# A change to a kernel

A Trainium2 kernel in raw Bass. Each change is traced through the code before it is run; then its result is given, and at the end why.

## The inputs

From the reference program:

~~~python
kernel_name = 'mk_adj_ffn_d2_adj_r2_04e87b'
~~~

The reference program's inputs, by name, type and shape:

~~~text
x: float32 [8, 1024, 128]
adj: int32 [8, 1024, 1024]
L0_gnn_W: float32 [128, 128]
L0_gnn_a: float32 [256, 1]
L0_ffn_gamma: float32 [128]
L0_ffn_beta: float32 [128]
L0_ffn_Wr: float32 [128, 8]
L0_ffn_br: float32 [8]
L0_ffn_W1: float32 [8, 128, 256]
L0_ffn_b1: float32 [8, 256]
L0_ffn_W2: float32 [8, 256, 128]
L0_ffn_b2: float32 [8, 128]
L1_gnn_W: float32 [128, 128]
L1_gnn_a: float32 [32]
L1_ffn_Wr: float32 [128, 8]
L1_ffn_br: float32 [8]
L1_ffn_ln_g: float32 [8, 128]
L1_ffn_ln_b: float32 [8, 128]
L1_ffn_W1: float32 [8, 128, 512]
L1_ffn_b1: float32 [8, 512]
L1_ffn_W2: float32 [8, 512, 128]
L1_ffn_b2: float32 [8, 128]
~~~

## The kernel

This version passes the check below. Parts that the changes do not touch are left out, as marked.

~~~python
import concourse.bass as bass
from concourse import mybir
from contextlib import ExitStack
P = 128
B, N, D = 8, 1024, 128
NT = N // P
HALF = N // 2
EPS = 1e-5
FP32, FP32R, BF16 = mybir.dt.float32, mybir.dt.float32r, mybir.dt.bfloat16
FP8, I32, U32 = mybir.dt.float8e4, mybir.dt.int32, mybir.dt.uint32
ALU = mybir.AluOpType
ACT = mybir.ActivationFunctionType
AX = mybir.AxisListType
def wait(eng, s, v):
    if not isinstance(v, int) or v > 0:
        eng.wait_ge(s, v)
# ... lines 17 to 35 left out
TB = 512
NB = B * N * 2 // TB + 7
# ... lines 38 to 41 left out
E = 8
NR = 12
EXW = 256 // P + 2 + D
# ... lines 45 to 47 left out
def router(nc, sb, sem, K, L, px, Wr, br, W1, b1, W2, b2, gamma, beta, RB, ex=None, padt=None, G=None):
    last = L == 1
    H = W1.shape[2]
    HB = H // P
    EX = HB + 2 + D
    x_sb, ident, tab = K["x"], K["ident"], K["tab"]
    rows_d, ex_d = K["xs_dram"], K["ex_dram"][L]
    S = lambda n: sem(f"r{L}_{n}")
    T = lambda n, s, d: sb(f"r{L}_{n}", s, d)
# ... lines 57 to 60 left out
    if ex is None:
        ex = T("ex", [P, E, EX], FP32)
        padt = T("padt", [P, 4, RW], FP32)
        G = T("G", [P, 2, NB, E - 1], FP32)
# ... lines 65 to 97 left out
    blk, blki = T("blk", [P, NB], FP32), T("blki", [P, NB], I32)
# ... lines 99 to 101 left out
    tb = T("tb", [P, 3, NB], FP32)
    lgp = px[0][:, 0:NT * E].rearrange("p (t e) -> p t e", e=E)
    pfx = px[1][:, 0:(NT + 1) * E].rearrange("p (t e) -> p t e", e=E)
    s_w, s_ex, s_exd, s_c, s_k, s_kd = S("w"), S("ex"), S("exd"), S("c"), S("k"), S("kd")
    s_wrg, s_bw, s_brp, s_br = S("wrg"), S("bw"), S("brp"), S("br")
    s_st, s_mv, s_v, s_vr, s_pwi, s_rs, s_nb = S("st"), S("mv"), S("v"), S("vr"), S("pwi"), S("rs"), S("nb")
    s_xl, s_dup, s_xp0, s_XTf, s_lg, s_lgr, s_lgu = S("xl"), S("dup"), S("xp0"), S("XTf"), S("lg"), S("lgr"), S("lgu")
    s_r, s_dif, s_e, s_oh, s_pp, s_pf = S("r"), S("dif"), S("e"), S("oh"), S("pp"), S("pf")
    s_meta, s_pos, s_t, s_tab, s_pad = S("meta"), S("pos"), S("t"), S("tab"), S("pad")
    s_sc = [S(f"sc{i}") for i in range(RB)]
    class R:
        pass
    def sp_setup(sp):
        sp.dma_start(wr[:, :], Wr).then_inc(s_w, 16)
        sp.dma_start(brb[:, :], br.rearrange("(o e) -> o e", o=1).to_broadcast([P, E])).then_inc(s_w, 16)
        with nc.allow_non_contiguous_dma(reason="small"):
            if not last:
                sp.dma_start(gam[:, :], gamma.rearrange("(d o) -> d o", o=1)).then_inc(s_w, 16)
                sp.dma_start(bet[:, :], beta.rearrange("(d o) -> d o", o=1)).then_inc(s_w, 16)
            for k in range(HB):
                sp.dma_start(ex[:, :, k:k + 1], b1.rearrange("e (k p) -> p e k", p=P)[:, :, k:k + 1]).then_inc(s_ex, 16)
            for v, col in ((gamma, HB), (beta, HB + 1)):
                if last:
                    sp.dma_start(ex[:, :, col:col + 1], v.rearrange("e (d o) -> d e o", o=1)).then_inc(s_ex, 16)
                else:
                    sp.dma_start(ex[:, :, col:col + 1], v.rearrange("(d e o) -> d e o", e=1, o=1).to_broadcast([P, E, 1])).then_inc(s_ex, 16)
            sp.dma_start(ex[:, :, HB + 2:EX], b2.rearrange("(o e) d -> o e d", o=1).to_broadcast([P, E, D])).then_inc(s_ex, 16)
    def sp_params(sp):
        sp.wait_ge(s_ex, 16 * (HB + 3))
        sp.dma_start(ex_d.rearrange("e p w -> p e w"), ex[:, :, :]).then_inc(s_exd, 16)
    def sp_pads(sp):
# ... lines 133 to 135 left out
        for e in range(E):
            first = sp.value_load(runi[0:1, e:e + 1], min_val=0, max_val=DUMMY)
            sp.dma_start(rows_d[bass.ds(first, TB), :].rearrange("(p r) w -> p r w", r=4), padt[:, :, :]).then_inc(s_pad, 16)
# ... lines 139 to 142 left out
    def pool_setup(pool):
        pool.iota(iotai[:, :], pattern=[[1, 16]], base=0, channel_multiplier=0).then_inc(s_c, 1)
        pool.iota(blki[:, :], pattern=[[1, NB]], base=0, channel_multiplier=0).then_inc(s_c, 1)
# ... lines 146 to 164 left out
    def pool_scatter(pool, c, k):
# ... lines 166 to 169 left out
        for t in range(NT):
            pool.indirect_dma_start(rows_d, bass.IndirectOffsetOnAxis(ap=pos[:, c % 2, k, t:t + 1], axis=0),
                                    row[:, c % RB, k, t, :], None, bounds_check=ROWS - 1, oob_is_err=False).then_inc(s_sc[c % RB], 16)
    def dve_setup(dve):
# ... lines 174 to 182 left out
        if last:
            dve.wait_ge(s_w, 32)
            dve.tensor_copy(wrg[:, :], wr[:, :]).then_inc(s_wrg, 1)
        else:
            dve.wait_ge(s_w, 64)
            dve.tensor_scalar(wrg[:, :], wr[:, :], gam[:, :], None, ALU.mult).then_inc(s_wrg, 1)
            dve.tensor_copy(betw[:, :], bet[:, :].to_broadcast([P, P])).then_inc(s_bw, 1)
        dve.wait_ge(s_k, 8)
    def dve_biases(dve):
        if not last:
# ... lines 193 to 216 left out
    def dve_choose(dve, c):
        r0 = c * NR
        io = iota[:, :].unsqueeze(1).to_broadcast([P, NT, E])
        wide = lambda a: a.unsqueeze(2).to_broadcast([P, NT, E])
        biases = brb[:, :].unsqueeze(1).to_broadcast([P, NT, E])
        dve.wait_ge(s_lgr, c + 1)
        if last:
# ... lines 224 to 247 left out
        dve.tensor_tensor(wgt[:, 0, :], top[:, 1, :], top[:, 0, :], ALU.subtract).then_inc(s_dif, 1)
        wait(dve, s_pp, c)
        dve.tensor_tensor(ohb[:, 0:NT, :], oh[:, 0, :, :], oh[:, 1, :, :], ALU.add).then_inc(s_oh, 1)
    def dve_place(dve, c):
# ... lines 252 to 264 left out
        dve.tensor_tensor(pall[:, :, :], pfs[:, 0:NT, :], run[:, :].unsqueeze(1).to_broadcast([P, NT, E]), ALU.add).then_inc(s_t, 1)
# ... lines 266 to 274 left out
    def dve_table(dve):
# ... lines 276 to 279 left out
        dve.tensor_tensor(cnt[:, :], run[:, :], run0[:, :], ALU.subtract).then_inc(s_t, 1)
        dve.tensor_copy(runi[:, :], run[:, :]).then_inc(s_t, 1)
        dve.wait_ge(s_t, t0 + 2)
        dve.tensor_tensor(over[:, :, :], cnt[:, :].unsqueeze(2).to_broadcast([P, E, 16]), m512[:, :].unsqueeze(1).to_broadcast([P, E, 16]), ALU.is_gt).then_inc(s_t, 1)
# ... lines 284 to 286 left out
        dve.tensor_tensor(cum[:, :, :], tri[:, :, :], nbk[:, :].unsqueeze(1).to_broadcast([P, E, E]), ALU.mult).then_inc(s_t, 1)
# ... lines 288 to 290 left out
        dve.tensor_tensor(G[:, 0, :, :], blk[:, :].unsqueeze(2).to_broadcast([P, NB, E - 1]), cbi[:, 0:E - 1].unsqueeze(1).to_broadcast([P, NB, E - 1]), ALU.is_ge).then_inc(s_t, 1)
        dve.tensor_tensor(tb[:, 2, :], blk[:, :], cbi[:, E - 1:E].to_broadcast([P, NB]), ALU.is_ge).then_inc(s_t, 1)
        dve.wait_ge(s_t, t0 + 8)
        dve.tensor_tensor(G[:, 1, :, :], G[:, 0, :, :], nbk[:, 0:E - 1].unsqueeze(1).to_broadcast([P, NB, E - 1]), ALU.mult).then_inc(s_t, 1)
# ... lines 295 to 297 left out
        dve.tensor_copy(tab[:, 0, :], tb[:, 0, :]).then_inc(s_t, 1)
# ... lines 299 to 307 left out
        dve.tensor_scalar(tab[:, 1, :], tb[:, 0, :], float(DUMMY), None, ALU.min).then_inc(s_tab, 1)
    def pe_setup(pe):
        if not last:
# ... lines 311 to 314 left out
    def pe_transpose(pe, c, g):
# ... lines 316 to 318 left out
        else:
            wait(pe, s_pf, c)
            if c == 0 and not last:
# ... lines 322 to 330 left out
    def pe_prefix(pe, c):
        pe.wait_ge(s_oh, 2 * c + 2)
        pe.matmul(px[1][:, 0:(NT + 1) * E], upper[:, :], ohb[:, :, :], start=True, stop=False)
        for t in range(NT):
            ins = pe.matmul(px[1][:, (t + 1) * E:(NT + 1) * E], ones[:, :], ohb[:, t, :].unsqueeze(1).to_broadcast([P, NT - t, E]), start=False, stop=(t == NT - 1))
        ins.then_inc(s_pp, 1)
    def act_normalise(act, c):
# ... lines 338 to 340 left out
        for t in range(NT):
            ins = act.activation(row[:, q, 0, t, 0:D], x_sb[:, c * NT + t, :], ACT.Identity, scale=pwo[:, v, 0, t:t + 1], bias=nb[:, v, t:t + 1])
            if t % 4 == 3:
                ins.then_inc(s_xl, 1)
    def act_copy(act, c):
        q = c % RB
        act.wait_ge(s_xl, c * 2 + 2)
        act.activation(row[:, q, 1, :, 0:D], row[:, q, 0, :, 0:D], ACT.Copy).then_inc(s_dup, 1)
    def act_evacuate(act, c, g):
        act.wait_ge(s_xp0, c * 2 + g + 1)
        wait(act, s_lg, c)
        act.activation(XTf[:, g * 512:(g + 1) * 512], px[g][:, :], ACT.Copy).then_inc(s_XTf, 1)
    def act_logits(act, c):
        act.wait_ge(s_lg, c + 1)
        wait(act, s_lgu, c)
        act.activation(lgr[:, :, :], lgp[:, :, :], ACT.Copy).then_inc(s_lgr, 1)
    def act_prefix(act, c):
        act.wait_ge(s_pp, c + 1)
        wait(act, s_t, 5 * (c - 1) + 4)
        act.activation(pfs[:, :, :], pfx[:, :, :], ACT.Copy).then_inc(s_pf, 1)
    R.sp_setup, R.sp_params, R.sp_pads = sp_setup, sp_params, sp_pads
    R.pool_setup, R.pool_roots, R.pool_gate, R.pool_scatter = pool_setup, pool_roots, pool_gate, pool_scatter
    R.dve_setup, R.dve_biases, R.dve_statistics, R.dve_shift, R.dve_choose, R.dve_place, R.dve_table = dve_setup, dve_biases, dve_statistics, dve_shift, dve_choose, dve_place, dve_table
    R.pe_setup, R.pe_transpose, R.pe_logits, R.pe_prefix = pe_setup, pe_transpose, pe_logits, pe_prefix
    R.act_normalise, R.act_copy, R.act_evacuate, R.act_logits, R.act_prefix = act_normalise, act_copy, act_evacuate, act_logits, act_prefix
    R.s_k, R.s_br, R.s_lgr, R.s_exd = s_k, s_br, s_lgr, s_exd
    return R
def phase_route(nc, sb, pb, sem, K, L, Wr, br, W1, b1, W2, b2, gamma, beta):
    px = [pb(f"r{L}_px{i}", [P, 512], FP32) for i in range(2)]
    R = router(nc, sb, sem, K, L, px, Wr, br, W1, b1, W2, b2, gamma, beta, 3)
    with nc.Block() as block:
        @block.sync
        def _(sp):
            R.sp_setup(sp)
            R.sp_params(sp)
            R.sp_pads(sp)
        @block.gpsimd
        def _(pool):
            R.pool_setup(pool)
            R.pool_roots(pool, 0)
            for c in range(B):
                if c + 1 < B:
                    R.pool_roots(pool, c + 1)
                if c:
                    R.pool_scatter(pool, c - 1, 0)
                    R.pool_scatter(pool, c - 1, 1)
                R.pool_gate(pool, c)
            R.pool_scatter(pool, B - 1, 0)
            R.pool_scatter(pool, B - 1, 1)
        @block.vector
        def _(dve):
            R.dve_setup(dve)
            R.dve_biases(dve)
            R.dve_statistics(dve, 0)
            R.dve_shift(dve, 0)
            for c in range(B):
                if c + 1 < B:
                    R.dve_statistics(dve, c + 1)
                R.dve_choose(dve, c)
                if c + 1 < B:
                    R.dve_shift(dve, c + 1)
                R.dve_place(dve, c)
            R.dve_table(dve)
        @block.tensor
        def _(pe):
            R.pe_setup(pe)
            for c in range(B):
                R.pe_transpose(pe, c, 0)
                R.pe_transpose(pe, c, 1)
                R.pe_logits(pe, c)
                R.pe_prefix(pe, c)
        @block.scalar
        def _(act):
            act.wait_ge(R.s_k, 2)
            for c in range(B):
                R.act_normalise(act, c)
                R.act_evacuate(act, c, 0)
                R.act_evacuate(act, c, 1)
                R.act_copy(act, c)
                R.act_logits(act, c)
                R.act_prefix(act, c)
def phase_blocks(nc, sb, pb, sem, K, L, Wr, br, W1, b1, W2, b2, gamma, beta):
    H = W1.shape[2]
    HB = H // P
    EX = HB + 2 + D
    NM = NB * HB
    AHEAD, SKEW, GS, XB, WB, YB, TR = 2, 2, 4, 8, 5, 3, 3
    last = L == 1
    x_sb, ident, tab = K["x"], K["ident"], K["tab"]
# ... lines 430 to 438 stand in the diff
    XTh, XTl = T("XTh", [P, TR, TB], FP32R), T("XTl", [P, TR, TB], FP32R)
    g = T("g", [P, GS, TB], FP32)
    yt = T("yt", [P, 2, 4, D], FP32)
    ys = T("ys", [P, YB, 4, D], FP32)
    yb = T("yb", [P, 2, NT, 2, D], FP32)
    hps = [pb(f"f{L}_hps{i}", [P, TB], FP32) for i in range(4)]
    ops = [pb(f"f{L}_ops{i}", [P, 4, D], FP32) for i in range(2)]
    xps = [pb(f"f{L}_xps{i}", [P, TB], FP32) for i in range(2)]
    s_X = [S(f"X{i}") for i in range(XB)]
    s_W = [S(f"W{i}") for i in range(WB)]
    s_xp, s_XT, s_XTl, s_wh, s_wl = S("xp"), S("XT"), S("XTl"), S("wh"), S("wl")
    s_h, s_g, s_y, s_yt, s_ysc = S("h"), S("g"), S("y"), S("yt"), S("ysc")
# ... lines 451 to 471 stand in the diff
            for b in range(B):
                wait(sp, s_add, 2 * (b - 1))
                sp.dma_start(yb[:, b % 2, :, :, :], y_d[b * N:(b + 1) * N, :, :].rearrange("(t p) k d -> p t k d", p=P)).then_inc(s_yl[b % 2], 16)
                if last and b:
                    sp.wait_ge(s_add, 2 * b)
                    sp.dma_start(K["out"][:, (b - 1) * NT:b * NT, :], x_sb[:, (b - 1) * NT:b * NT, :]).then_inc(s_out, 16)
            if last:
                sp.wait_ge(s_add, 2 * B)
                sp.dma_start(K["out"][:, (B - 1) * NT:B * NT, :], x_sb[:, (B - 1) * NT:B * NT, :]).then_inc(s_out, 16)
                sp.wait_ge(s_out, 16 * B)
        @block.gpsimd
        def _(pool):
            for i in range(NB):
                pool.wait_ge(s_ysc, i + 1)
                for r in range(4):
                    pool.indirect_dma_start(y_d.rearrange("n k d -> (n k) d"), bass.IndirectOffsetOnAxis(ap=Xb[:, i % XB, r, D:D + 1].bitcast(U32), axis=0),
                                            ys[:, i % YB, r, :], None, bounds_check=2 * B * N - 1, oob_is_err=False).then_inc(s_ys[i % YB], 16)
        @block.vector
        def _(dve):
            def split_x(i):
                dve.wait_ge(s_XT, 2 * i + 2)
                wait(dve, s_h, (i - TR + 1) * HB)
# ... lines 494 to 503 stand in the diff
                wait(dve, s_ys[i % YB], 64 * (i // YB))
                dve.tensor_tensor(ys[:, i % YB, :, :], yt[:, i % 2, :, :], Xb[:, i % XB, :, D + 1:D + 2].to_broadcast([P, 4, D]), ALU.mult).then_inc(s_ysc, 1)
            for i in range(AHEAD):
                split_w(i)
# ... lines 508 to 517 stand in the diff
                xb = x_sb[:, b * NT:(b + 1) * NT, :]
                dve.tensor_tensor(xb, xb, yb[:, b % 2, :, 0, :], ALU.add).then_inc(s_add, 1)
                dve.wait_ge(s_add, 2 * b + 1)
                dve.tensor_tensor(xb, xb, yb[:, b % 2, :, 1, :], ALU.add).then_inc(s_add, 1)
        @block.tensor
        def _(pe):
            def transpose_block(i):
                pe.wait_ge(s_X[i % XB], 16 * (i // XB + 1))
                wait(pe, s_XT, 2 * (i - 1))
                for r in range(4):
                    ins = pe.transpose(xps[i % 2][:, r * P:(r + 1) * P], Xb[:, i % XB, r, 0:D], ident[:, :])
                ins.then_inc(s_xp, 1)
            def hidden(m):
                i, k = m // HB, m % HB
                t, sl = i % TR, slice(k * P, (k + 1) * P)
                if k == 0:
                    pe.wait_ge(s_wl, i + 1)
                    pe.wait_ge(s_XTl, i + 1)
                wait(pe, s_g, m - 3)
                pe.matmul(hps[m % 4][:, :], w1h[:, t, sl], XTh[:, t, :], start=True, stop=False)
                pe.matmul(hps[m % 4][:, :], w1h[:, t, sl], XTl[:, t, :], start=False, stop=False)
                pe.matmul(hps[m % 4][:, :], w1l[:, t, sl], XTh[:, t, :], start=False, stop=True).then_inc(s_h, 1)
            def outputs(m):
                i, k = m // HB, m % HB
# ... lines 542 to 549 stand in the diff
            for m in range(NM + SKEW):
                if m < NM:
                    hidden(m)
                    if m % HB == 0 and m // HB + AHEAD < NB:
                        transpose_block(m // HB + AHEAD)
                if m >= SKEW:
                    outputs(m - SKEW)
        @block.scalar
# ... lines 558 to 573 stand in the diff
            for m in range(NM):
# ... lines 575 to 585 stand in the diff
    clip = sb("clip", [P, NT, N], BF16)
    mask0 = sb("mask0", [P, 2, NT, N], FP8)
    mask1 = sb("mask1", [P, 2, NT, HALF], FP8)
    xl = sb("xl", [P, NT, D], FP32)
    xT = sb("xT", [P, N], FP32)
    V = sb("V", [P, 2, NT, D + 1], FP32)
    Pt = sb("Pt", [P, 2, NT, HALF], FP32)
    u = sb("u", [P, 2, N], FP32)
    stats = sb("stats", [P, NT, 6], FP32)
    mv = sb("mv", [P, NT, 2], FP32)
    rstd = sb("rstd", [P, NT, 1], FP32)
    powc = sb("powc", [P, NT, 1], FP32)
    dcol = sb("dcol", [P, NT], FP32)
    dmax = sb("dmax", [P, 2], FP32)
    ndmax = sb("ndmax", [P, 1], FP32)
    F = sb("F", [P, 2, NT], FP32)
    Wext = sb("Wext", [P, D + 2], FP32)
    WT = sb("WT", [P, D], FP32)
    a2 = sb("a2", [P, 2], FP32)
    Wsrc = sb("Wsrc", [P, P], FP32)
    hsum = sb("hsum", [P, 2, D], FP32)
    lone = sb("lone", [P, NT], FP32)
    den = sb("den", [P, NT], FP32)
    rden = sb("rden", [P, NT], FP32)
    lr = sb("lr", [P, 2, NT], FP32)
    att = sb("att", [P, 2, NT, D], FP32)
    neg = sb("neg", [P, NT, D], FP32)
    ident, identb = K["ident"], K["identb"]
    ones = sb("ones", [P, P], FP32)
    adjT = [pb(f"adjT{i}", [P, NT, P], BF16) for i in range(2)]
    sbc = [pb(f"sbc{i}", [P, HALF], FP32) for i in range(2)]
    misc = pb("misc", [P, 512], FP32)
    HG = [(0, 3), (3, 3), (6, 2)]
    out = [pb(f"attout{i}", [P, 512], FP32) for i in range(3)]
    CE = D + 2
    scratch = raw[:, :, :].rearrange("p t j -> p (t j)").bitcast(FP32)
    R = router(nc, sb, sem, K, 0, sbc, *layer, RB=2,
               ex=att[:, :, :, :].rearrange("p s t d -> p (s t d)")[:, 0:E * EXW].rearrange("p (e w) -> p e w", w=EXW),
               padt=scratch[:, 0:4 * RW].rearrange("p (r w) -> p r w", w=RW),
               G=scratch[:, N:N + 2 * NB * (E - 1)].rearrange("p (k n e) -> p k n e", k=2, e=E - 1))
    s_x0, s_xr, s_w = sem("g0_x0"), sem("g0_xr"), sem("g0_w")
    s_raw = [sem(f"g0_raw{i}") for i in range(NT)]
    s_clip = sem("g0_clip")
    s_adjT = [sem(f"g0_adjT{i}") for i in range(2)]
    s_mask = sem("g0_mask")
    s_mst = [sem(f"g0_mst{i}") for i in range(2)]
    s_stat, s_m, s_var, s_rstd, s_xl = sem("g0_stat"), sem("g0_m"), sem("g0_var"), sem("g0_rstd"), sem("g0_xl")
    s_xp, s_xT = sem("g0_xp"), sem("g0_xT")
    s_hp, s_V = sem("g0_hp"), sem("g0_V")
    s_sbc, s_u, s_F = sem("g0_sbc"), sem("g0_u"), sem("g0_F")
    s_dm, s_dM, s_nd = sem("g0_dm"), sem("g0_dM"), sem("g0_nd")
    s_hs, s_hsum = sem("g0_hs"), sem("g0_hsum")
    s_Pt = [sem(f"g0_Pt{i}") for i in range(2)]
    s_out, s_den, s_rd, s_att, s_full = sem("g0_out"), sem("g0_den"), sem("g0_rd"), sem("g0_att"), sem("g0_full")
    s_neg, s_e, s_up = sem("g0_neg"), sem("g0_e"), sem("g0_up")
    s_setup, s_wt, s_dv = sem("g0_setup"), sem("g0_wt"), sem("g0_dv")
    x_v = x_dram.rearrange("b (t p) d -> p (b t) d", p=P)
    adj_v = adj.rearrange("b (t p) j -> b t p j", p=P)
    with nc.Block() as block:
        @block.sync
        def _(sp):
            def load(c):
                for t in range(NT):
                    wait(sp, s_clip, (c - 1) * NT + t + 1)
                    sp.dma_start(raw[:, t, :], adj_v[bass.ds(c, 1), t, :, :].rearrange("o p j -> (o p) j")).then_inc(s_raw[t], 16)
            sp.dma_start(x_sb[:, 0:NT, :], x_v[:, 0:NT, :]).then_inc(s_x0, 16)
            sp.dma_start(Wext[:, 0:D], W).then_inc(s_w, 16)
            sp.dma_start(a2[:, 0:1], a[0:D, :]).then_inc(s_w, 16)
            sp.dma_start(a2[:, 1:2], a[D:2 * D, :]).then_inc(s_w, 16)
            load(0)
            sp.dma_start(x_sb[:, NT:B * NT, :], x_v[:, NT:B * NT, :]).then_inc(s_xr, 16)
            R.sp_setup(sp)
            def step(b):
                if b < B - 2:
                    load(b + 2)
                if b == -1:
                    R.sp_params(sp)
                for hf in range(2):
                    sp.wait_ge(s_mask, (b + 1) * NT + 4 * (hf + 1))
                    sp.dma_start(mask_dram[bass.ds(b + 1, 1), :, :, hf * (HALF // 4):(hf + 1) * (HALF // 4)].rearrange("o p j i -> (o p) j i"),
# ... lines 666 to 702 left out
        def _(dve):
# ... lines 704 to 708 left out
            dve.tensor_copy(Wsrc[:, :], out[0][:, 0:1].to_broadcast([P, P])).then_inc(s_dv, 1)
# ... lines 710 to 716 left out
            def normalise(c):
                xt = lambda t: x_sb[:, bass.ds(c * NT + t, 1), :].rearrange("p o d -> p (o d)")
# ... lines 719 to 729 left out
                for t in range(NT):
                    ins = dve.tensor_scalar(xl[:, t, :], xt(t), mv[:, t, 0:1], rstd[:, t, :], ALU.subtract, ALU.mult)
# ... lines 732 to 755 left out
            def update(b, s):
# ... lines 757 to 764 left out
                xb = x_sb[:, bass.ds(b * NT, NT), :].rearrange("p t d -> p (t d)")
                dve.scalar_tensor_tensor(xb, att[:, s, :, :].rearrange("p t d -> p (t d)"), 0.0, xb, ALU.max, ALU.add).then_inc(s_up, 1)
            def update_negative(b):
                xb = x_sb[:, bass.ds(b * NT, NT), :].rearrange("p t d -> p (t d)")
# ... lines 769 to 897 left out
        def _(act):
# ... lines 899 to 906 left out
            def evacuate_xT(c, g):
                act.wait_ge(s_xp, c * 2 + g + 1)
                wait(act, s_sbc, c * 2)
                act.activation(xT[:, g * 512:(g + 1) * 512], misc[:, :], ACT.Copy).then_inc(s_xT, 1)
            def values(c, f, g):
# ... lines 912 to 914 left out
                act.activation(V[:, f, t0:t0 + n, 0:D], hv[:, :, 0:D], ACT.Copy)
                act.activation(dcol[:, t0:t0 + n], hv[:, :, D + 1], ACT.Copy).then_inc(s_V, 1)
            def total(c, f):
                act.wait_ge(s_hs, c + 1)
                wait(act, s_full, c - 1)
                act.activation(hsum[:, f, :], misc[:, 0:D], ACT.Copy).then_inc(s_hsum, 1)
            def factors(c, f):
                act.wait_ge(s_dM, c + 1)
                wait(act, s_Pt[1], c - 1)
                for hf in range(2):
                    act.wait_ge(s_sbc, c * 2 + hf + 1)
                    act.activation(u[:, f, hf * HALF:(hf + 1) * HALF], sbc[hf][:, :], ACT.Relu, bias=dmax[:, 1:2]).then_inc(s_u, 1)
                act.wait_ge(s_u, c * 3 + 2)
                act.activation(u[:, f, :], u[:, f, :], ACT.Exp, scale=-1.0).then_inc(s_u, 1)
                act.wait_ge(s_nd, c + 1)
                act.wait_ge(s_u, c * 3 + 3)
                act.activation(F[:, f, :], dcol[:, :], ACT.Exp, bias=ndmax[:, :]).then_inc(s_F, 1)
            def scale(b, s, g):
# ... lines 933 to 938 left out
                for t in range(t0, t0 + n):
                    c0 = (t - t0) * (D + 1)
                    act.activation(att[:, s, t, :], out[g][:, c0:c0 + D], ACT.Copy, scale=rden[:, t:t + 1]).then_inc(s_att, 1)
            def step(b, r, q, done, work, prepare):
                s = b % 2
                for t in range(NT):
# ... lines 945 to 950 left out
                    if t == 0 and done:
                        scale(b - 1, 1 - s, 1)
                    if t == 1 and done:
                        scale(b - 1, 1 - s, 2)
# ... lines 955 to 970 left out
                    if t == 6 and work:
                        scale(b, s, 0)
# ... lines 973 to 975 left out
def phase_gat1(nc, sb, pb, sem, K, W, a):
# ... lines 977 to 983 left out
    S = lambda n: sem(f"g1_{n}")
    T = lambda n, s, d: sb(f"g1_{n}", s, d)
# ... lines 986 to 1022 left out
    s_c, s_w, s_ws, s_mask = S("c"), S("w"), S("ws"), S("mask")
    s_st, s_m, s_var, s_rstd, s_xl, s_xp, s_xT, s_hp, s_hV = (S(n) for n in "st m var rstd xl xp xT hp hV".split())
    s_dpm, s_dM, s_nd, s_zf, s_zd, s_z, s_F, s_E = (S(n) for n in "dpm dM nd zf zd z F E".split())
    s_gv, s_g32, s_hi, s_rem, s_mid, s_G = (S(n) for n in "gv g32 hi rem mid G".split())
    s_row_ready = [S(f"row{i}") for i in range(4)]
    s_e1p, s_e1, s_e1st, s_cmp, s_cmpA, s_near, s_bp, s_Bf, s_ap, s_Af = (S(n) for n in "e1p e1 e1st cmp cmpA near bp Bf ap Af".split())
    s_prod, s_sum, s_rden, s_on, s_x = (S(n) for n in "prod sum rden on x".split())
# ... lines 1030 to 1032 left out
    def combine(eng, b, s):
# ... lines 1034 to 1038 left out
        eb = lambda k: EE[:, s, k, :, :].unsqueeze(3).to_broadcast([P, NT, NH, C])
        eng.tensor_tensor(t1[:, :, :, :], Bf[:, s, :, :, 0:C], eb(0), ALU.mult).then_inc(s_prod, 1)
        eng.tensor_tensor(t2[:, :, :, :], Af[:, s, :, :, :], Bf[:, s, :, :, C:2 * C], ALU.subtract).then_inc(s_prod, 1)
# ... lines 1042 to 1045 left out
    def add(eng, b):
# ... lines 1047 to 1049 left out
        eng.tensor_tensor(onx[:, :, :, :], t1[:, :, :, 0:HD], rden[:, :, :, :].to_broadcast([P, NT, NH, HD]), ALU.mult).then_inc(s_on, 1)
        eng.wait_ge(s_on, b + 1)
        xb = x_sb[:, bass.ds(b * NT, NT), :].rearrange("p t d -> p (t d)")
# ... lines 1053 to 1057 left out
    with nc.Block() as block:
        @block.sync
        def _(sp):
            sp.dma_start(Wext[:, 0:D], W).then_inc(s_w, 16)
            sp.dma_start(ab[:, :], a.rearrange("(o e) -> o e", o=1).to_broadcast([P, 2 * HD])).then_inc(s_w, 16)
            def load_row(b, h):
# ... lines 1064 to 1068 left out
                sp.dma_start(s_row[:, h % 4, :], rows_dram[bass.ds(b, 1), h, :].to_broadcast([P, N])).then_inc(s_row_ready[h % 4], 16)
            def step(b, s, done, work, prepare):
# ... lines 1071 to 1073 left out
                if prepare:
# ... lines 1075 to 1077 left out
                    sp.dma_start(mask[:, 1 - s, :, :].bitcast(I32),
                                 mask_dram[bass.ds(b + 1, 1), :, :, :].rearrange("o p j i -> (o p) j i")).then_inc(s_mask, 16)
# ... lines 1080 to 1082 left out
                if prepare:
                    sp.wait_ge(s_e1, (b + 1) * 2 + 2)
                    sp.dma_start(rows_dram[bass.ds(b + 1, 1), :, :].rearrange("o h n -> (o h) n"), e1T[:, :]).then_inc(s_e1st, 16)
            software_pipeline(sp, step)
        @block.gpsimd
        def _(pool):
# ... lines 1089 to 1096 left out
            def split(c, f):
# ... lines 1098 to 1100 left out
                pool.tensor_tensor(rem[:, :, :, :], g32[:, :, :, :], G[:, f, :, :, 0, :], ALU.subtract).then_inc(s_rem, 1)
                pool.wait_ge(s_mid, c + 1)
                pool.wait_ge(s_rem, c + 1)
                pool.tensor_tensor(G[:, f, :, :, 2, :], rem[:, :, :, :], G[:, f, :, :, 1, :], ALU.subtract).then_inc(s_G, 1)
# ... lines 1105 to 1119 left out
        def _(dve):
            dve.wait_ge(s_w, 32)
            for k in range(2):
                dve.tensor_tensor(wtmp[:, k, :].rearrange("p (h d) -> p h d", d=HD), Wext[:, 0:D].rearrange("p (h d) -> p h d", d=HD),
                                  ab[:, k * HD:(k + 1) * HD].unsqueeze(1).to_broadcast([P, NH, HD]), ALU.mult).then_inc(s_ws, 1)
# ... lines 1125 to 1127 left out
            def normalise_at(c, n):
                xt = lambda t: x_sb[:, bass.ds(c * NT + t, 1), :].rearrange("p o d -> p (o d)")
# ... lines 1130 to 1139 left out
                if n == NORM:
                    dve.wait_ge(s_rstd, c + 1)
                    wait(dve, s_xp, c * 2)
                    for t in range(NT):
                        ins = dve.tensor_scalar(xl[:, t, :], xt(t), mv[:, t, 0:1], rstd[:, t:t + 1], ALU.subtract, ALU.mult)
                        if t % 4 == 3:
                            ins.then_inc(s_xl, 1)
            def prepare_at(c, f, n):
# ... lines 1148 to 1158 left out
                if n == EXPONENTS:
                    dve.wait_ge(s_dM, c + 1)
                    mx = dmax[:, :].unsqueeze(1).to_broadcast([P, NT, NH])
                    wait(dve, s_F, c * 2)
                    wait(dve, s_E, c * 2)
                    dve.tensor_tensor(zz[:, 0, :, :], e2, mx, ALU.subtract).then_inc(s_zf, 1)
# ... lines 1165 to 1170 left out
                    for k in range(2):
                        dve.tensor_tensor(zz[:, 1 + k, :, :], zz[:, 1 + k, :, :], zz[:, 3, :, :], ALU.subtract).then_inc(s_z, 1)
                if n == SCALED:
# ... lines 1174 to 1176 left out
                    for k in range(2):
                        fk = FF[:, k, :, :].unsqueeze(3)
                        dve.tensor_tensor(g32[:, :, :, k * C:k * C + HD], hV[:, :, 0:D].rearrange("p t (h d) -> p t h d", d=HD),
                                          fk.to_broadcast([P, NT, NH, HD]), ALU.mult).then_inc(s_gv, 1)
# ... lines 1181 to 1287 left out
        def _(act):
            def compare(b, s, h):
# ... lines 1290 to 1294 left out
                for j in range(BY_DVE[h], NT):
                    ins = act.activation(near[:, h % 4, j, :], s_row[:, h % 4, :], ACT.Relu, scale=STEEP, bias=steep[:, s, j, h:h + 1], saturate=False)
                ins.then_inc(s_cmpA, 1)
            def evacuate_at(c, f, n):
                if n in EVAC_XT:
# ... lines 1300 to 1302 left out
                    act.activation(xT[:, f, g * 512:(g + 1) * 512], misc[:, :], ACT.Copy).then_inc(s_xT, 1)
            def prepare_at(c, f, n):
                if n == EVAC_E1:
                    wait(act, s_e1st, c * 16)
                    for g in range(2):
                        act.wait_ge(s_e1p, c * 2 + g + 1)
                        act.activation(e1T[:, g * 512:(g + 1) * 512], e1_ps[g][:, :], ACT.Copy).then_inc(s_e1, 1)
                if n == FACTORS:
# ... lines 1311 to 1313 left out
                    act.activation(FF[:, 0, :, :], zz[:, 0, :, :], ACT.Exp, bias=K["lift"][:, :]).then_inc(s_F, 1)
                    act.activation(FF[:, 1, :, :], zz[:, 0, :, :], ACT.Exp, bias=K["lift"][:, :], scale=ALPHA).then_inc(s_F, 1)
# ... lines 1316 to 1319 left out
                if n == HIGH:
# ... lines 1321 to 1324 left out
                    act.activation(G[:, f, :, :, 0, :], g32[:, :, :, :], ACT.Copy).then_inc(s_hi, 1)
                if n == MIDDLE:
                    act.wait_ge(s_rem, c + 1)
                    act.activation(G[:, f, :, :, 1, :], rem[:, :, :, :], ACT.Copy).then_inc(s_mid, 1)
# ... lines 1329 to 1340 left out
def build(nc, A, out, stop=9):
    outer = ExitStack()
    with outer:
        sem = lambda n: outer.enter_context(nc.semaphore(n))
        keep = lambda n, s, d: outer.enter_context(nc.sbuf_tensor(n, s, d))
        K = dict(x=keep("x_sb", [P, B * NT, D], FP32), mask_dram=nc.dram_tensor("mask_dram", (B, P, NT, N // 4), I32, kind="Internal").ap(),
                 ident=keep("ident", [P, P], FP32), identb=keep("identb", [P, P], BF16), lift=keep("lift", [P, 1], FP32))
        K["rows_dram"] = nc.dram_tensor("rows_dram", (B, 8, N), FP32, kind="Internal").ap()
        K["xs_dram"] = nc.dram_tensor("xs_dram", (ROWS, RW), FP32, kind="Internal").ap()
        K["y_dram"] = nc.dram_tensor("y_dram", (B * N, 2, D), FP32, kind="Internal").ap()
        K["ex_dram"] = [nc.dram_tensor(f"ex{L}_dram", (E, P, H // P + 2 + D), FP32, kind="Internal").ap() for L, H in ((0, 256), (1, 512))]
        K["tab"] = keep("tab", [P, 2, NB], I32)
        K["out"] = out.rearrange("b (t p) d -> p (b t) d", p=P)
        K["rmax"] = bass.bass_isa.ReduceOp.max
# ... lines 1355 to 1366 left out
        def phase(f, *args):
            with ExitStack() as ctx:
                sb = lambda n, s, d: ctx.enter_context(nc.sbuf_tensor(n, s, d))
                pb = lambda n, s, d: ctx.enter_context(nc.psum_tensor(n, s, d))
# ... lines 1371 to 1377 left out
        layers = [[A[f"L{L}_ffn_" + n] for n in ("Wr", "br", "W1", "b1", "W2", "b2") + (("gamma", "beta"), ("ln_g", "ln_b"))[L]] for L in range(2)]
# ... lines 1379 to 1398 left out
~~~

## The check

Each version is built for the chip and then run in the instruction-level simulator with its race detector on. The run must end, and the outputs must be finite and agree with the reference within bounds. A version can fail by a data race, a semaphore race, a deadlock, NaN or inf, wrong values, a read of memory that it has not written, or a refusal by the build. The simulator fills memory that was never written with NaN and refuses most reads of bytes that still belong to an earlier tile. The race detector takes semaphore waits and drains, with what follows from them, as order. Queue order serves between TensorE's matmuls and transposes, except in the row-tile case below; on another engine it does not order a compute instruction's write after an earlier compute instruction's read, whatever the distance. It also counts as data races, when nothing orders them, two engines on one PSUM bank and 32-partition quadrant, reads included; two matmuls from different row tiles of one tiling mode into one bank and quadrant; and two Pool instructions in which different Q7 cores both read or both write the same 16 partitions, the cores being counted from each operand's start partition. A wait on an engine's compute instruction covers its earlier compute instructions. Most reads of SBUF or PSUM bytes last written under another tensor's name are refused, padding included.

## Change 1, to the kernel above

~~~diff
--- before.py
+++ after.py
@@ -430,9 +430,14 @@
     rows_d, y_d, ex_d = K["xs_dram"], K["y_dram"], K["ex_dram"][L]
     S = lambda n: sem(f"f{L}_{n}")
     T = lambda n, s, d: sb(f"f{L}_{n}", s, d)
-    w1 = T("w1", [P, WB, H], FP32)
-    w2 = T("w2", [P, WB, HB, D], FP32)
-    ex = T("ex", [P, WB, EX], FP32)
+    resident = not last
+    WN = E if resident else WB
+    w1 = T("w1", [P, WN * H], FP32)
+    w2 = T("w2", [P, WN * H], FP32)
+    exa = T("exa", [P, WN * EX], FP32)
+    w2b = T("w2b", [P, TR, HB, D], FP32) if resident else w2[:, :].rearrange("p (n k d) -> p n k d", k=HB, d=D)
+    ex = T("exb", [P, TR, EX], FP32) if resident else exa[:, :].rearrange("p (n w) -> p n w", w=EX)
+    WR = TR if resident else WB
     w1h, w1l = T("w1h", [P, TR, H], FP32R), T("w1l", [P, TR, H], FP32R)
     Xb = T("Xb", [P, XB, 4, RW], FP32)
     XTf = T("XTf", [P, 2, TB], FP32)
@@ -451,21 +456,31 @@
     s_ys = [S(f"ys{i}") for i in range(YB)]
     s_yl = [S(f"yl{i}") for i in range(2)]
     s_add, s_out = S("add"), S("out")
+    s_all, s_ex, s_w2 = S("all"), S("ex"), S("w2")
     with nc.Block() as block:
         @block.sync
         def _(sp):
             def load_block(i):
-                e = sp.value_load(tab[0:1, 0, i:i + 1], min_val=0, max_val=E - 1)
+                if not resident:
+                    e = sp.value_load(tab[0:1, 0, i:i + 1], min_val=0, max_val=E - 1)
                 first = sp.value_load(tab[0:1, 1, i:i + 1], min_val=0, max_val=DUMMY)
                 if i >= XB:
                     sp.wait_ge(s_ys[(i - XB) % YB], 64 * ((i - XB) // YB + 1))
                 sp.dma_start(Xb[:, i % XB, :, :], rows_d[bass.ds(first, TB), :].rearrange("(p r) w -> p r w", r=4)).then_inc(s_X[i % XB], 16)
+                if resident:
+                    return
                 if i >= WB:
                     sp.wait_ge(s_yt, i - WB + 1)
-                sp.dma_start(w1[:, i % WB, :], W1[bass.ds(e, 1), :, :].rearrange("o p h -> (o p) h")).then_inc(s_W[i % WB], 16)
+                slot = slice((i % WB) * H, (i % WB + 1) * H)
+                sp.dma_start(w1[:, slot], W1[bass.ds(e, 1), :, :].rearrange("o p h -> (o p) h")).then_inc(s_W[i % WB], 16)
                 sp.dma_start(ex[:, i % WB, :], ex_d[bass.ds(e, 1), :, :].rearrange("o p w -> (o p) w")).then_inc(s_W[i % WB], 16)
-                sp.dma_start(w2[:, i % WB, :, :], W2[bass.ds(e, 1), :, :].rearrange("o (k p) d -> p (o k) d", p=P)).then_inc(s_W[i % WB], 16)
-            for i in range(NB):
+                sp.dma_start(w2b[:, i % WB, :, :], W2[bass.ds(e, 1), :, :].rearrange("o (k p) d -> p (o k) d", p=P)).then_inc(s_W[i % WB], 16)
+            if resident:
+                load_block(0)
+                sp.dma_start(exa[:, :].rearrange("p (e w) -> p e w", w=EX), ex_d.rearrange("e p w -> p e w")).then_inc(s_all, 16)
+                sp.dma_start(w1[:, :].rearrange("p (e h) -> p e h", h=H), W1.rearrange("e p h -> p e h")).then_inc(s_all, 16)
+                sp.dma_start(w2[:, :].rearrange("p (n d) -> p n d", d=D), W2.rearrange("e (k p) d -> p (e k) d", p=P)).then_inc(s_all, 16)
+            for i in range(1 if resident else 0, NB):
                 load_block(i)
             for i in range(YB):
                 sp.wait_ge(s_ys[i], 64 * (NB // YB))
@@ -494,10 +509,16 @@
                 dve.tensor_tensor(XTl[:, i % TR, :], XTf[:, i % 2, :], XTh[:, i % TR, :], ALU.subtract).then_inc(s_XTl, 1)
             def split_w(i):
                 dve.wait_ge(s_wh, i + 1)
-                dve.tensor_tensor(w1l[:, i % TR, :], w1[:, i % WB, :], w1h[:, i % TR, :], ALU.subtract).then_inc(s_wl, 1)
+                if resident:
+                    e = dve.value_load(tab[0:1, 0, i:i + 1], min_val=0, max_val=E - 1)
+                    wait(dve, s_y, (i - TR + 1) * HB)
+                    dve.tensor_copy(w2b[:, i % TR, :, :].rearrange("p k d -> p (k d)"), w2[:, bass.ds(e * H, H)]).then_inc(s_w2, 1)
+                    dve.tensor_tensor(w1l[:, i % TR, :], w1[:, bass.ds(e * H, H)], w1h[:, i % TR, :], ALU.subtract).then_inc(s_wl, 1)
+                else:
+                    dve.tensor_tensor(w1l[:, i % TR, :], w1[:, (i % WB) * H:(i % WB + 1) * H], w1h[:, i % TR, :], ALU.subtract).then_inc(s_wl, 1)
             def gate_block(i):
                 dve.wait_ge(s_y, (i + 1) * HB)
-                b2b = ex[:, i % WB, HB + 2:EX].unsqueeze(1).to_broadcast([P, 4, D])
+                b2b = ex[:, i % WR, HB + 2:EX].unsqueeze(1).to_broadcast([P, 4, D])
                 wait(dve, s_ysc, i - 1)
                 dve.tensor_tensor(yt[:, i % 2, :, :], ops[i % 2][:, :, :], b2b, ALU.add).then_inc(s_yt, 1)
                 dve.wait_ge(s_yt, i + 1)
@@ -508,10 +529,11 @@
                 split_x(i)
             for i in range(NB):
                 if i + AHEAD < NB:
-                    split_x(i + AHEAD)
                     split_w(i + AHEAD)
                 if i:
                     gate_block(i - 1)
+                if i + AHEAD < NB:
+                    split_x(i + AHEAD)
             gate_block(NB - 1)
             for b in range(B):
                 dve.wait_ge(s_yl[b % 2], 16 * (b // 2 + 1))
@@ -542,8 +564,10 @@
                 pe.wait_ge(s_g, m + 1)
                 if k == 0:
                     wait(pe, s_yt, i - 1)
+                    if resident:
+                        pe.wait_ge(s_w2, i + 1)
                 for r in range(4):
-                    ins = pe.matmul(ops[i % 2][:, r, :], g[:, m % GS, r * P:(r + 1) * P], w2[:, i % WB, k, :], start=(k == 0 and r == 0), stop=(k == HB - 1 and r == 3))
+                    ins = pe.matmul(ops[i % 2][:, r, :], g[:, m % GS, r * P:(r + 1) * P], w2b[:, i % WR, k, :], start=(k == 0 and r == 0), stop=(k == HB - 1 and r == 3))
                 ins.then_inc(s_y, 1)
             for i in range(AHEAD):
                 transpose_block(i)
@@ -558,16 +582,27 @@
         def _(act):
             def split_x(i):
                 act.wait_ge(s_xp, i + 1)
-                act.wait_ge(s_W[i % WB], 48 * (i // WB + 1))
-                scale, bias = ex[:, i % WB, HB:HB + 1], ex[:, i % WB, HB + 1:HB + 2]
+                if resident:
+                    act.wait_ge(s_ex, i + 1)
+                else:
+                    act.wait_ge(s_W[i % WB], 48 * (i // WB + 1))
+                scale, bias = ex[:, i % WR, HB:HB + 1], ex[:, i % WR, HB + 1:HB + 2]
                 wait(act, s_h, (i - TR + 1) * HB)
                 act.activation(XTh[:, i % TR, :], xps[i % 2][:, :], ACT.Identity, scale=scale, bias=bias).then_inc(s_XT, 1)
                 wait(act, s_XTl, i - 1)
                 act.activation(XTf[:, i % 2, :], xps[i % 2][:, :], ACT.Identity, scale=scale, bias=bias).then_inc(s_XT, 1)
             def split_w(i):
-                act.wait_ge(s_W[i % WB], 48 * (i // WB + 1))
-                wait(act, s_h, (i - TR + 1) * HB)
-                act.activation(w1h[:, i % TR, :], w1[:, i % WB, :], ACT.Copy).then_inc(s_wh, 1)
+                if resident:
+                    act.wait_ge(s_all, 48)
+                    e = act.value_load(tab[0:1, 0, i:i + 1], min_val=0, max_val=E - 1)
+                    wait(act, s_yt, i - TR + 1)
+                    act.activation(ex[:, i % TR, :], exa[:, bass.ds(e * EX, EX)], ACT.Copy).then_inc(s_ex, 1)
+                    wait(act, s_h, (i - TR + 1) * HB)
+                    act.activation(w1h[:, i % TR, :], w1[:, bass.ds(e * H, H)], ACT.Copy).then_inc(s_wh, 1)
+                else:
+                    act.wait_ge(s_W[i % WB], 48 * (i // WB + 1))
+                    wait(act, s_h, (i - TR + 1) * HB)
+                    act.activation(w1h[:, i % TR, :], w1[:, (i % WB) * H:(i % WB + 1) * H], ACT.Copy).then_inc(s_wh, 1)
             for i in range(AHEAD):
                 split_w(i)
                 split_x(i)
@@ -575,11 +610,11 @@
                 i, k = m // HB, m % HB
                 act.wait_ge(s_h, m + 1)
                 wait(act, s_y, m - GS + 1)
-                act.activation(g[:, m % GS, :], hps[m % 4][:, :], ACT.Gelu, bias=ex[:, i % WB, k:k + 1]).then_inc(s_g, 1)
+                act.activation(g[:, m % GS, :], hps[m % 4][:, :], ACT.Gelu, bias=ex[:, i % WR, k:k + 1]).then_inc(s_g, 1)
                 if k == 0 and i + AHEAD < NB:
+                    split_w(i + AHEAD)
+                if k == HB // 2 and i + AHEAD < NB:
                     split_x(i + AHEAD)
-                if k == HB // 2 and i + AHEAD < NB:
-                    split_w(i + AHEAD)
 def phase_gat0(nc, sb, pb, sem, K, x_dram, adj, W, a, layer):
     x_sb, mask_dram = K["x"], K["mask_dram"]
     raw = sb("raw", [P, NT, N], I32)
~~~

### Trace

1. The diff, hunk by hunk.
- Hunk 1: for layer 0 (`resident`), `w1`, `w2` and `exa` hold all E=8 experts; `w2b` and `ex` ("exb") are new rings of TR=3 slots. For layer 1 they are views of `w2` and `exa` with WB=5 slots.
- Hunk 2: new `s_all`, `s_ex`, `s_w2`; three bulk DMAs replace the per-block weight loads and their `s_yt` wait in layer 0.
- Hunk 3: DVE `split_w` copies `w2` to `w2b` and reads `w1` at a register offset; `b2b` uses slot `i % WR`.
- Hunk 4: DVE loop order becomes `split_w(i+2)`, `gate_block(i-1)`, `split_x(i+2)`.
- Hunk 5: PE waits on `s_w2` and reads `w2b`.
- Hunk 6: ACT `split_x` waits on `s_ex`; ACT `split_w` copies `exa` to `ex` and `w1` to `w1h`.
- Hunk 7: ACT issues `split_w(i+2)` at k==0 and `split_x(i+2)` at k==HB//2; Gelu reads slot `i % WR`.

2. Constants. NB = 8·1024·2//512 + 7 = 39. Layer 0: H=256, HB=2, EX=132. Layer 1: H=512, HB=4, EX=134. SKEW=2, AHEAD=2, TR=3.

3. Space in layer 0, per partition: `w1` 8192, `w2` 8192, `exa` 4224, `w2b` 3072, `ex` 1584 bytes, 25264 in all. Layer 1 has 10240 + 10240 + 2680 for the same names and twice the bytes in `w1h`/`w1l` (12288 against 6144), so layer 0 stays below layer 1.

4. Bulk loads. `exa` viewed [128,8,132] matches `ex_d` as `p e w`. `w2` viewed [128,16,128] matches `p (e k) d`; expert e occupies columns e·256 to e·256+255, which `bass.ds(e * H, H)` selects. Three DMAs give 48, and ACT waits for the full 48. DVE reads `w1` and `w2` after `s_wh >= i+1`, which follows that wait. e ≤ 7 keeps every slice in bounds. The operands are fp32 in SBUF on ACT and DVE; whether the builder accepts register offsets there is not shown by the printed lines. Both engines now load from `tab`, written in an earlier phase; the body of `phase` is left out.

5. PE order in layer 0. Iteration m issues `hidden(m)`, at even m `transpose_block(m/2+2)`, then `outputs(m-2)`. So `hidden(2j)` precedes `outputs(2j-2)` and `outputs(2j-1)`, the outputs of block j-1.

6. Does the new wait `wait(dve, s_y, (i - TR + 1) * HB)` close a cycle? In DVE trip i, `split_w(i+2)` needs `s_y >= 2i`, which is `outputs(2i-1)`, issued at PE iteration 2i+1. Before that PE needs:
- `hidden(2i)`: `s_wl`, `s_XTl >= i+1`, from DVE trip i-2.
- `outputs(2i-2)`: `s_yt >= i-2` (gate i-3, trip i-2) and `s_w2 >= i` (trip i-3).
- `transpose_block(i+2)`: `s_XT >= 2i+2`, from ACT `split_x(i)`.
All come from earlier trips. Trip 1: `split_w(3)` waits for `s_y >= 2`, PE iteration 3, which needs only the prologue and Gelu 0 and 1. This wait alone makes no cycle.

7. Does `wait(act, s_yt, i - TR + 1)` close one? ACT `split_w(j+2)` follows Gelu(2j) and needs `s_yt >= j`, which is `gate_block(j-1)`, in DVE trip j. In that trip DVE first runs `split_w(j+2)`, whose first line is `dve.wait_ge(s_wh, i + 1)`, that is `s_wh >= j+3`. `s_wh` reaches j+3 only through the `w1h` copy of ACT `split_w(j+2)`, which stands behind the `s_yt` wait.

8. The same with numbers.
- j=0: ACT `split_w(2)` calls `wait(act, s_yt, 0)`, which is skipped; `s_wh` goes to 3. DVE trip 0 runs `split_w(2)`, no gate, then `split_x(2)` after ACT `split_x(2)`, which follows Gelu(1).
- j=1: after Gelu(2), ACT `split_w(3)` waits for `s_yt >= 1`. `s_wh` is 3.
- DVE trip 1: `split_w(3)` waits for `s_wh >= 4`. `gate_block(0)` comes after it on the same queue.
- The only printed increment of `s_yt` is the `yt` add in `gate_block`, and the only ones of `s_wh` are in ACT `split_w`.
A `wait_ge` holds the instructions behind it on its queue. ACT waits for `gate_block(0)`, and DVE cannot reach it until ACT passes that wait. The cycle is closed on every schedule.

9. Is the loop order read correctly? After hunk 4 the body is `if i + AHEAD < NB: split_w(i + AHEAD)`, then `if i: gate_block(i - 1)`, then `split_x`. The gate stands between the two, behind `split_w`. PE meanwhile finishes `outputs(1)` only if Gelu(1) ran, which it did; `hidden(3)` runs, `outputs(3)` needs Gelu(3), which sits behind the stuck ACT wait. PE stops too, and Pool has `s_ysc` at 0.

10. Is any race met before the stop? Accesses up to that point:
- `ex` slots 0, 1, 2 are each written once. ACT `split_x(i)` waits `s_ex >= i+1` before its pointer reads. Gelu of block i reads the slot after that wait on the same engine.
- `w2b` slots 0 to 2 are written once; PE reads slot 0 after `s_w2 >= 1`.
- `w1l` slot 2 is a first write, read by `hidden(4)` after `s_wl >= 3`.
- `xps[0]`: `transpose_block(2)` waits `s_XT >= 2`, both reads of `split_x(0)`. ACT `split_x(2)` waits `s_xp >= 3`.
- `XTf` slot 0 is rewritten by `split_x(2)` after `s_XTl >= 1`.
- `s_all` is waited at its full total only; `s_ex`, `s_w2` have one producer each.
No unordered pair appears before the stop.

11. Later trips, had they run. The `ex` copy for block j+2 overwrites slot (j-1)%3; the gate's read is covered by the `s_yt` wait, and the Gelu reads by the chain `s_g`, `s_y`, `s_yt`. The `w2b` copy is covered by `s_y`. These orderings are sound as data protection, but the first one is what blocks.

12. Layer 1. ACT `split_w(j+2)` waits on `s_W`, loaded after `s_yt >= j-2` (gate j-3, trip j-2), and `s_h >= 4j`. No cycle there, and the views address the same bytes as the old shapes. This phase comes after layer 0 and is not reached.

13. Weighing. The ACT–DVE cycle at `split_w(3)` of layer 0 is certain on every schedule and rests on printed lines only. No race or unwritten read precedes it. The one thing that could come earlier is a build refusal of the register-offset operands, for which the printed lines give no evidence. The forecast is a deadlock in the layer 0 block phase.

Verdict before the run: it deadlocks (chance of passing: 2 in 100).

### Result

The version deadlocked.

~~~text
DeadlockException: Deadlock detected!
simulate(): machine quiescent with 21 timeline(s) still parked — deadlock:
  Core 0: ACT waits for DVE, DVE waits for ACT.
  The program has branches, so an instruction said to be still to come may never run.
  Core 0: ACT is stuck at I-23650 (FusedRegOps, just before kernel.py:599): f0_yt (Sem122) is 0 and must be >= 1. DVE I-6528 (TensorTensor, kernel.py:523) would add 1, but comes 7 instructions after I-6508, where DVE is stuck; 38 more instructions would add to it.
  Core 0: DVE is stuck at I-6508 (TensorLoad, kernel.py:513): f0_wh (Sem117) is 3 and must be >= 4. ACT I-8835 (Activation, kernel.py:601) would add 1, but comes 3 instructions after I-23650, where ACT is stuck; 35 more instructions would add to it.
  Core 0: PE is stuck at I-7705 (Matmult, kernel.py:570): f0_g (Sem120) is 3 and must be >= 4. ACT I-8837 (Activation, kernel.py:613) would add 1, but comes 4 instructions after I-23650, where ACT is stuck; 74 more instructions would add to it.
  Core 0: PL is stuck at I-5933 (RegisterMove, just before kernel.py:502): f0_ysc (Sem123) is 0 and must be >= 1. DVE I-6530 (TensorTensor, kernel.py:526) would add 1, but comes 8 instructions after I-6508, where DVE is st
~~~

## Trying a fix

Steps 7 and 8 hold: ACT, stuck on `f0_yt` 0 of 1, is `split_w(3)`; DVE, stuck on `f0_wh` 3 of 4, is `split_w(3)` ahead of `gate_block(0)`. The gate must go first, since the `s_yt` wait protects the `ex` slot.

~~~diff
--- before.py
+++ after.py
@@ -529,9 +529,8 @@
                 split_x(i)
             for i in range(NB):
-                if i + AHEAD < NB:
-                    split_w(i + AHEAD)
                 if i:
                     gate_block(i - 1)
                 if i + AHEAD < NB:
+                    split_w(i + AHEAD)
                     split_x(i + AHEAD)
             gate_block(NB - 1)
~~~

In trip j, `gate_block(j-1)` needs `s_y >= HB * j`. That rests on splits of earlier trips and on Gelu(HB*j-1), which ACT issues before `split_w(j+2)`. ACT then gets `s_yt >= j` and DVE gets `s_wh >= j+3`. The same order closes no cycle with HB = 4 in layer 1. Ring waits, counts and space do not change. What remains is a fault in what the failing run did not reach, `gate_block(0)` and layer 1 among it. Chance of passing: 90 in 100.

The patched version passed the check.

The run confirms that issuing `gate_block(i - 1)` first frees both queues and that no later fault trips this check; the patched version was not run on a chip. The fault is cured, with the resident experts kept. Given up is issuing `split_w` ahead of the gate, in layer 1 too. "The gate must go first" is too strong: in ACT `split_w`, the `w1h` copy could come before the `s_yt` wait, though no run tested that.

## Why change 1 failed

The deciding rule comes from the code: each engine's waits hold what is behind them on its queue, so two queues never move once each waits for an increment that stands behind the other's wait. Before the change ScalarE's `split_w(i)` had no `s_yt` wait of its own. Its `s_W` wait led to the gate through SyncE, whose reload of a slot waited for `s_yt >= i - WB + 1`. With five slots that gate lay in an earlier VectorE trip than the one that ran `split_w(i)`.

A chip would hang too: the Trainium skill, "Debugging Trainium Hangs", names an unsatisfiable set of semaphore waits as a cause of hangs.

The trace in hindsight. Steps 7 and 8 decided it, and they hold. Step 9 holds: PE runs on through `hidden(4)`, `outputs(2)` and `hidden(5)`, and stops at `outputs(3)` in iteration 5, which is the printed `f0_g` 3 against 4. Step 4 rested on the left-out body of `phase` for the order of `tab`. The result settles the doubt of steps 4 and 13: the build accepted the register-offset operands. The trace named no second fault, and the patched version, which passed, met none. Its pass also agrees with step 11, that the ring waits are sound as protection.

To carry over. When a change adds a slot-release wait on one engine, or reorders the loop of the engine that gives the release, follow the first trip where the wait is nonzero. Check that the releasing instruction is not queued behind a wait whose increment depends, directly or through other engines, on what the first engine issues only after its release wait.
